# First complete version: raw-semaphore kernel for a layer norm feeding a 16-head causal attention branch and a six-layer local-attention and feed-forward branch

A Trainium2 kernel in raw Bass, reviewed for correctness before it was run.

## The reference

~~~python
import numpy as np
import jax
import jax.numpy as jnp
def _softmax(x, axis=-1):
    return jax.nn.softmax(x, axis=axis)
def _gelu(x):
    return jax.nn.gelu(x, approximate=True)
def _silu(x):
    return jax.nn.silu(x)
def _sigmoid(x):
    return jax.nn.sigmoid(x)
def _layernorm(x, axis=-1, eps=1e-05):
    m = jnp.mean(x, axis=axis, keepdims=True)
    v = jnp.var(x, axis=axis, keepdims=True)
    return (x - m) / jnp.sqrt(v + eps)
def _scatter_add(tgt, idx, src, axis=0):
    return tgt.at[idx].add(src)
def _segment_sum(src, seg, n):
    return jax.ops.segment_sum(src, seg, n)
kernel_name = 'mk_prb_d1_jaxref_r8_6dbaef'
def setup_inputs(seed: int=0):
    np.random.seed(seed)
    _w = jnp.asarray
    def _L0_attn_setup():
        import jax, jax.numpy as jnp
        import numpy as np
        B, S, E, H = (4, 128, 128, 16)
        D = E // H
        NEG_INF = -1000000000.0
        def _xavier(key, shape, fan_in, fan_out):
            a = (6.0 / (fan_in + fan_out)) ** 0.5
            return jax.random.uniform(key, shape, jnp.float32, -a, a)
        key = jax.random.key(seed)
        kx, kq, kk, kv, ko = jax.random.split(key, 5)
        x = jax.random.normal(kx, (B, S, E), jnp.float32)
        Wq = _xavier(kq, (H, D, D), D, D)
        Wk = _xavier(kk, (H, D, D), D, D)
        Wv = _xavier(kv, (H, D, D), D, D)
        W_O = _xavier(ko, (E, E), E, E)
        return {'x': x, 'Wq': Wq, 'Wk': Wk, 'Wv': Wv, 'W_O': W_O}
    _L0_attn_in = _L0_attn_setup()
    def _L0_ffn_setup():
        import jax, jax.numpy as jnp
        import numpy as np
        DIM = 128
        DEPTH = 6
        HEADS = 16
        DIM_HEAD = 64
        WINDOW = 32
        INNER = HEADS * DIM_HEAD
        DIM_INNER = int(DIM * 4 * 2 / 3)
        QK_SCALE = 8.0
        def shift_tokens(t):
            a, s = jnp.split(t, 2, -1)
            s = jnp.pad(s, ((0, 0), (1, 0), (0, 0)))[:, :-1]
            return jnp.concatenate([a, s], -1)
        def l2norm(t):
            return t / jnp.maximum(jnp.linalg.norm(t, axis=-1, keepdims=True), 1e-12)
        def rotate_half(x):
            x1, x2 = jnp.split(x, 2, -1)
            return jnp.concatenate([-x2, x1], -1)
        def rotary_tables(n):
            half = jnp.arange(0, DIM_HEAD, 2, dtype=jnp.float32)
            inv_freq = 1.0 / 10000.0 ** (half / DIM_HEAD)
            t = jnp.arange(n, dtype=jnp.float32)
            freqs = t[:, None] * inv_freq[None, :]
            freqs = jnp.concatenate([freqs, freqs], -1)
            base_scale = (half + 0.4 * DIM_HEAD) / (1.4 * DIM_HEAD)
            power = (t - n // 2) / (WINDOW // 2)
            scale = base_scale[None, :] ** power[:, None]
            scale = jnp.concatenate([scale, scale], -1)
            return (freqs, scale)
        def local_attention(q, k, v):
            b, h, n, d = q.shape
            w = WINDOW
            nw = n // w
            bq = q.reshape(b, h, nw, w, d)
            bk = k.reshape(b, h, nw, w, d)
            bv = v.reshape(b, h, nw, w, d)
            def look(t):
                p = jnp.pad(t, ((0, 0), (0, 0), (1, 0), (0, 0), (0, 0)))
                return jnp.concatenate([p[:, :, :nw], p[:, :, 1:]], axis=3)
            bk2, bv2 = (look(bk), look(bv))
            seq = jnp.arange(n).reshape(nw, w)
            seq_p = jnp.pad(seq, ((1, 0), (0, 0)), constant_values=-1)
            jt = jnp.concatenate([seq_p[:nw], seq_p[1:]], axis=1)
            it = seq[:, :, None]
            jb = jt[:, None, :]
            mask = (it < jb) | (it > jb + w) | (jb == -1)
            sim = jnp.einsum('bhwie,bhwje->bhwij', bq, bk2) * QK_SCALE
            sim = jnp.where(mask, -jnp.finfo(sim.dtype).max, sim)
            attn = jax.nn.softmax(sim, -1)
            out = jnp.einsum('bhwij,bhwje->bhwie', attn, bv2)
            return out.reshape(b, h, n, d)
        def attn_layer(x, Wqkv, qs, ksc, Wo):
            b, n, _ = x.shape
            qkv = x @ Wqkv
            q, k, v = jnp.split(qkv, 3, -1)
            sh = lambda t: t.reshape(b, n, HEADS, DIM_HEAD).transpose(0, 2, 1, 3)
            q, k, v = (sh(q), sh(k), sh(v))
            q = l2norm(q) * qs
            k = l2norm(k) * ksc
            freqs, scale = rotary_tables(n)
            cos, sin = (jnp.cos(freqs), jnp.sin(freqs))
            q = q * cos * scale + rotate_half(q) * sin * scale
            inv = 1.0 / scale
            k = k * cos * inv + rotate_half(k) * sin * inv
            out = local_attention(q, k, v)
            out = out.transpose(0, 2, 1, 3).reshape(b, n, INNER)
            return out @ Wo
        def ffn_layer(x, g, bln, W1, b1, W2, b2):
            mu = x.mean(-1, keepdims=True)
            var = ((x - mu) ** 2).mean(-1, keepdims=True)
            xn = (x - mu) / jnp.sqrt(var + 1e-05) * g + bln
            hg = xn @ W1 + b1
            a, gate = jnp.split(hg, 2, -1)
            return a * jax.nn.gelu(gate, approximate=False) @ W2 + b2
        key = jax.random.key(seed)
        ks = jax.random.split(key, 8)
        B, N = (2, 256)
        init = lambda k, shape: jax.random.normal(k, shape, jnp.float32) * 0.02
        return {'x': jax.random.normal(ks[0], (B, N, DIM), jnp.float32), 'Wqkv': init(ks[1], (DEPTH, DIM, 3 * INNER)), 'q_scale': jnp.ones((DEPTH, DIM_HEAD), jnp.float32), 'k_scale': jnp.ones((DEPTH, DIM_HEAD), jnp.float32), 'Wo': init(ks[2], (DEPTH, INNER, DIM)), 'ln_g': jnp.ones((DEPTH, DIM), jnp.float32), 'ln_b': jnp.zeros((DEPTH, DIM), jnp.float32), 'W1': init(ks[3], (DEPTH, DIM, 2 * DIM_INNER)), 'b1': jnp.zeros((DEPTH, 2 * DIM_INNER), jnp.float32), 'W2': init(ks[4], (DEPTH, DIM_INNER, DIM)), 'b2': jnp.zeros((DEPTH, DIM), jnp.float32)}
    _L0_ffn_in = _L0_ffn_setup()
    _d = {'L0_attn_x': _L0_attn_in['x'], 'L0_attn_Wq': _L0_attn_in['Wq'], 'L0_attn_Wk': _L0_attn_in['Wk'], 'L0_attn_Wv': _L0_attn_in['Wv'], 'L0_attn_W_O': _L0_attn_in['W_O'], 'L0_ffn_Wqkv': _L0_ffn_in['Wqkv'], 'L0_ffn_q_scale': _L0_ffn_in['q_scale'], 'L0_ffn_k_scale': _L0_ffn_in['k_scale'], 'L0_ffn_Wo': _L0_ffn_in['Wo'], 'L0_ffn_ln_g': _L0_ffn_in['ln_g'], 'L0_ffn_ln_b': _L0_ffn_in['ln_b'], 'L0_ffn_W1': _L0_ffn_in['W1'], 'L0_ffn_b1': _L0_ffn_in['b1'], 'L0_ffn_W2': _L0_ffn_in['W2'], 'L0_ffn_b2': _L0_ffn_in['b2']}
    _x0 = _d['L0_attn_x']
    _d['L0_attn_x'] = jax.random.normal(jax.random.fold_in(jax.random.key(seed), 1), (2, 1024, 128), dtype=_x0.dtype)
    del _x0
    return _d
def reference(L0_attn_x, L0_attn_Wq, L0_attn_Wk, L0_attn_Wv, L0_attn_W_O, L0_ffn_Wqkv, L0_ffn_q_scale, L0_ffn_k_scale, L0_ffn_Wo, L0_ffn_ln_g, L0_ffn_ln_b, L0_ffn_W1, L0_ffn_b1, L0_ffn_W2, L0_ffn_b2):
    def _L0_attn_ref(x, Wq, Wk, Wv, W_O):
        import jax, jax.numpy as jnp
        import numpy as np
        B, S, E, H = (4, 128, 128, 16)
        D = E // H
        NEG_INF = -1000000000.0
        def _xavier(key, shape, fan_in, fan_out):
            a = (6.0 / (fan_in + fan_out)) ** 0.5
            return jax.random.uniform(key, shape, jnp.float32, -a, a)
        b, s, e = x.shape
        h = Wq.shape[0]
        d = e // h
        xh = x.reshape(b, s, h, d).transpose(0, 2, 1, 3)
        Q = jnp.einsum('bhsd,hde->bhse', xh, Wq)
        K = jnp.einsum('bhsd,hde->bhse', xh, Wk)
        V = jnp.einsum('bhsd,hde->bhse', xh, Wv)
        scale = 1.0 / jnp.sqrt(jnp.asarray(d, x.dtype))
        scores = jnp.einsum('bhsd,bhtd->bhst', Q, K) * scale
        causal = jnp.tril(jnp.ones((s, s), bool))
        scores = jnp.where(causal, scores, NEG_INF)
        attn = jax.nn.softmax(scores, axis=-1)
        out = jnp.einsum('bhst,bhtd->bhsd', attn, V)
        cat = out.transpose(0, 2, 1, 3).reshape(b, s, e)
        scrambled = cat.transpose(0, 2, 1).reshape(b, s, e)
        return scrambled @ W_O
    def _L0_ffn_ref(x, Wqkv, q_scale, k_scale, Wo, ln_g, ln_b, W1, b1, W2, b2):
        import jax, jax.numpy as jnp
        import numpy as np
        DIM = 128
        DEPTH = 6
        HEADS = 16
        DIM_HEAD = 64
        WINDOW = 32
        INNER = HEADS * DIM_HEAD
        DIM_INNER = int(DIM * 4 * 2 / 3)
        QK_SCALE = 8.0
        def shift_tokens(t):
            a, s = jnp.split(t, 2, -1)
            s = jnp.pad(s, ((0, 0), (1, 0), (0, 0)))[:, :-1]
            return jnp.concatenate([a, s], -1)
        def l2norm(t):
            return t / jnp.maximum(jnp.linalg.norm(t, axis=-1, keepdims=True), 1e-12)
        def rotate_half(x):
            x1, x2 = jnp.split(x, 2, -1)
            return jnp.concatenate([-x2, x1], -1)
        def rotary_tables(n):
            half = jnp.arange(0, DIM_HEAD, 2, dtype=jnp.float32)
            inv_freq = 1.0 / 10000.0 ** (half / DIM_HEAD)
            t = jnp.arange(n, dtype=jnp.float32)
            freqs = t[:, None] * inv_freq[None, :]
            freqs = jnp.concatenate([freqs, freqs], -1)
            base_scale = (half + 0.4 * DIM_HEAD) / (1.4 * DIM_HEAD)
            power = (t - n // 2) / (WINDOW // 2)
            scale = base_scale[None, :] ** power[:, None]
            scale = jnp.concatenate([scale, scale], -1)
            return (freqs, scale)
        def local_attention(q, k, v):
            b, h, n, d = q.shape
            w = WINDOW
            nw = n // w
            bq = q.reshape(b, h, nw, w, d)
            bk = k.reshape(b, h, nw, w, d)
            bv = v.reshape(b, h, nw, w, d)
            def look(t):
                p = jnp.pad(t, ((0, 0), (0, 0), (1, 0), (0, 0), (0, 0)))
                return jnp.concatenate([p[:, :, :nw], p[:, :, 1:]], axis=3)
            bk2, bv2 = (look(bk), look(bv))
            seq = jnp.arange(n).reshape(nw, w)
            seq_p = jnp.pad(seq, ((1, 0), (0, 0)), constant_values=-1)
            jt = jnp.concatenate([seq_p[:nw], seq_p[1:]], axis=1)
            it = seq[:, :, None]
            jb = jt[:, None, :]
            mask = (it < jb) | (it > jb + w) | (jb == -1)
            sim = jnp.einsum('bhwie,bhwje->bhwij', bq, bk2) * QK_SCALE
            sim = jnp.where(mask, -jnp.finfo(sim.dtype).max, sim)
            attn = jax.nn.softmax(sim, -1)
            out = jnp.einsum('bhwij,bhwje->bhwie', attn, bv2)
            return out.reshape(b, h, n, d)
        def attn_layer(x, Wqkv, qs, ksc, Wo):
            b, n, _ = x.shape
            qkv = x @ Wqkv
            q, k, v = jnp.split(qkv, 3, -1)
            sh = lambda t: t.reshape(b, n, HEADS, DIM_HEAD).transpose(0, 2, 1, 3)
            q, k, v = (sh(q), sh(k), sh(v))
            q = l2norm(q) * qs
            k = l2norm(k) * ksc
            freqs, scale = rotary_tables(n)
            cos, sin = (jnp.cos(freqs), jnp.sin(freqs))
            q = q * cos * scale + rotate_half(q) * sin * scale
            inv = 1.0 / scale
            k = k * cos * inv + rotate_half(k) * sin * inv
            out = local_attention(q, k, v)
            out = out.transpose(0, 2, 1, 3).reshape(b, n, INNER)
            return out @ Wo
        def ffn_layer(x, g, bln, W1, b1, W2, b2):
            mu = x.mean(-1, keepdims=True)
            var = ((x - mu) ** 2).mean(-1, keepdims=True)
            xn = (x - mu) / jnp.sqrt(var + 1e-05) * g + bln
            hg = xn @ W1 + b1
            a, gate = jnp.split(hg, 2, -1)
            return a * jax.nn.gelu(gate, approximate=False) @ W2 + b2
        for i in range(DEPTH):
            x = attn_layer(shift_tokens(x), Wqkv[i], q_scale[i], k_scale[i], Wo[i]) + x
            x = ffn_layer(shift_tokens(x), ln_g[i], ln_b[i], W1[i], b1[i], W2[i], b2[i]) + x
        return x
    x = L0_attn_x
    xn = _layernorm(x, axis=-1)
    x = x + _L0_attn_ref(xn, L0_attn_Wq, L0_attn_Wk, L0_attn_Wv, L0_attn_W_O) + _L0_ffn_ref(xn, L0_ffn_Wqkv, L0_ffn_q_scale, L0_ffn_k_scale, L0_ffn_Wo, L0_ffn_ln_g, L0_ffn_ln_b, L0_ffn_W1, L0_ffn_b1, L0_ffn_W2, L0_ffn_b2)
    return x
_drawn_inputs = setup_inputs
def setup_inputs(seed=0):
    import zlib
    import numpy as np
    out = dict(_drawn_inputs(seed))
    spreads = {'L0_ffn_q_scale': (1.0, 0.6),
     'L0_ffn_k_scale': (1.0, 0.6),
     'L0_ffn_ln_g': (1.0, 0.6),
     'L0_ffn_ln_b': (0.0, 0.8),
     'L0_ffn_b1': (0.0, 0.8),
     'L0_ffn_b2': (0.0, 0.1)}
    factors = {'L0_ffn_W1': 3.713, 'L0_ffn_W2': 3.644}
    for name, (base, spread) in spreads.items():
        noise = np.random.default_rng([zlib.crc32(name.encode()), seed]).standard_normal(out[name].shape)
        drawn = base * np.exp(spread * noise) if base else spread * noise
        out[name] = jnp.asarray(drawn.astype(out[name].dtype))
    for name, factor in factors.items():
        out[name] = (out[name] * factor).astype(out[name].dtype)
    return out
~~~

## The kernel

A first version; none has passed the check yet.

The kernel normalises x once and runs causal attention in a transposed form, with Q, K and the row maxima split into three bf16 parts so that bf16 matmuls keep fp32 accuracy. The six local-attention and feed-forward layers are then software-pipelined as Python generators over 128-token tiles. A small `Program` class records one instruction queue per engine, gives each compute engine a completion semaphore and each DMA stream its own, and drops waits already made. Four PSUM bank pairs rotate through `take` and `give`, and one SBUF arena is carved twice, once for each phase.

~~~python
from contextlib import ExitStack
import numpy as np
import concourse.bass as bass
from concourse import mybir
F32 = mybir.dt.float32
BF16 = mybir.dt.bfloat16
I32 = mybir.dt.int32
ALU = mybir.AluOpType
ACT = mybir.ActivationFunctionType
AX_X = mybir.AxisListType.X
P = 128
BANK = 512
PAIR = 2 * BANK
EPS = 1e-5
NORM_FLOOR = 1e-12
MASKED = -1e30
RSQRT_MAGIC = float(0x5F3759DF)
A_HEADS = 16
A_DIM = 8
A_SLOT = 32
A_PER_GROUP = P // A_SLOT
A_GROUPS = A_HEADS // A_PER_GROUP
HEADS = 16
HEAD_DIM = 64
HALF = HEAD_DIM // 2
WINDOW = 32
SIM_SCALE = 8.0
INNER = HEADS * HEAD_DIM
CHUNKS = INNER // P
WPT = P // WINDOW
GROUP = 4
def rotary_constants(n):
    f = np.float32
    half = np.arange(0, HEAD_DIM, 2, dtype=f)
    inv_freq = f(1.0) / np.power(f(10000.0), half / f(HEAD_DIM)).astype(f)
    t = np.arange(n, dtype=f)
    freqs = (t[:, None] * inv_freq[None, :]).astype(f)
    base = (half + f(0.4 * HEAD_DIM)) / f(1.4 * HEAD_DIM)
    power = (t - f(n // 2)) / f(WINDOW // 2)
    scale = np.power(base[None, :], power[:, None]).astype(f)
    cos, sin = np.cos(freqs), np.sin(freqs)
    tab_c = np.zeros((n, 2, HEAD_DIM), f)
    tab_s = np.zeros((n, 2, HEAD_DIM), f)
    for m, s in enumerate((scale, f(1.0) / scale)):
        tab_c[:, m, :HALF] = tab_c[:, m, HALF:] = cos * s
        tab_s[:, m, :HALF] = -sin * s
        tab_s[:, m, HALF:] = sin * s
    return tab_c, tab_s
def mask_constants():
    i = np.arange(P)
    ident = np.eye(P, dtype=np.float32)
    rows = np.where(i[None, :] <= i[:, None], 0.0, MASKED).astype(np.float32)
    r = (i % WINDOW)[:, None]
    k = np.arange(2 * WINDOW)[None, :]
    win = np.where((k >= r) & (k <= r + WINDOW), 0.0, MASKED).astype(np.float32)
    win0 = win.copy()
    win0[:WINDOW, :WINDOW] = MASKED
    one_row = ((i % A_SLOT) == A_DIM).astype(np.float32)[:, None]
    return np.concatenate([ident, rows, rows.T, win, win0, one_row], axis=1)
class Program:
    def __init__(self, nc, ctx):
        self.nc, self.ctx = nc, ctx
        self.queues = {e: [] for e in ("tensor", "vector", "scalar", "gpsimd", "sync")}
        self.done = {e: ctx.enter_context(nc.semaphore(f"{e}_done")) for e in ("tensor", "vector", "scalar", "gpsimd")}
        self.count = {e: 0 for e in self.done}
        self.seen = {e: {} for e in self.queues}
        self.dma = {}
    def wait(self, engine, marks):
        for key, sem, value in marks:
            if self.seen[engine].get(key, 0) < value:
                self.seen[engine][key] = value
                self.queues[engine].append(lambda e, sem=sem, value=value: e.wait_ge(sem, value))
    def run(self, engine, instruction, after=(), mark=True):
        self.wait(engine, after)
        if engine != "tensor" and self.count[engine]:
            self.wait(engine, [(engine, self.done[engine], self.count[engine])])
        if not mark:
            self.queues[engine].append(instruction)
            return None
        self.count[engine] += 1
        sem = self.done[engine]
        self.queues[engine].append(lambda e: instruction(e).then_inc(sem, 1))
        return (engine, sem, self.count[engine])
    def load(self, stream, out, in_, after=(), engine="sync"):
        if stream not in self.dma:
            self.dma[stream] = [self.ctx.enter_context(self.nc.semaphore(f"dma_{stream}")), 0]
        entry = self.dma[stream]
        entry[1] += 16
        sem = entry[0]
        self.wait(engine, after)
        self.queues[engine].append(lambda e: e.dma_start(out, in_).then_inc(sem, 16))
        return (f"dma_{stream}", sem, entry[1])
    def emit(self, block):
        for name in self.queues:
            def body(engine, queue=self.queues[name]):
                for instruction in queue:
                    instruction(engine)
            {"tensor": block.tensor, "vector": block.vector, "scalar": block.scalar,
             "gpsimd": block.gpsimd, "sync": block.sync}[name](body)
def build(nc, ins, out, scratch, parts_dram):
    x, consts, tab_c, tab_s = ins["x"], ins["consts"], ins["tab_c"], ins["tab_s"]
    batches, seq, dim = x.shape
    layers = ins["Wqkv"].shape[0]
    tiles = seq // P
    all_tiles = batches * tiles
    ff = ins["W2"].shape[1]
    ff_rows = [min(P, ff - P * c) for c in range((ff + P - 1) // P)]
    assert dim == P and ins["Wqkv"].shape[2] == 3 * INNER
    with ExitStack() as ctx:
        prog = Program(nc, ctx)
        run, load = prog.run, prog.load
        def sb(name, shape, dt=F32):
            return ctx.enter_context(nc.sbuf_tensor(name, shape, dt))
        banks = ctx.enter_context(nc.psum_tensor("banks", [P, 4, PAIR], F32))
        free_pairs = [(i, []) for i in range(4)]
        def take():
            i, marks = free_pairs.pop(0)
            return i, banks[:, i, :], marks
        def give(i, *marks):
            free_pairs.append((i, list(marks)))
        cst = sb("cst", [P, consts.shape[1]])
        ident = cst[:, 0:P]
        one_row = cst[:, 3 * P + 4 * WINDOW:3 * P + 4 * WINDOW + 1]
        cst_b = sb("cst_b", [P, 3 * P + 4 * WINDOW], BF16)
        ident_b = cst_b[:, 0:P]
        mask_rows, mask_cols = cst_b[:, P:2 * P], cst_b[:, 2 * P:3 * P]
        win_b = sb("win_b", [P, 2, 8, 2 * WINDOW], BF16)
        base_c, base_s = sb("base_c", [P, tiles, 2, HEAD_DIM]), sb("base_s", [P, tiles, 2, HEAD_DIM])
        c_loaded = load("const", cst[:, :], consts)
        X = sb("X", [P, all_tiles, P])
        x_loaded = load("x", X[:, :, :], x.rearrange("b (t p) d -> p (b t) d", p=P))
        for tab, src in ((base_c, tab_c), (base_s, tab_s)):
            tabs_loaded = load("tabs", tab[:, :, :, :], src.rearrange("(t p) m d -> p t m d", p=P))
        c_ready = run("vector", lambda e: e.tensor_copy(cst_b[:, :], cst[:, 0:3 * P + 4 * WINDOW]), [c_loaded])
        for m in range(2):
            at = 3 * P + 2 * WINDOW * m
            c_ready = run("vector", lambda e, m=m, at=at: e.tensor_copy(
                win_b[:, m, :, :], cst_b[:, at:at + 2 * WINDOW].unsqueeze(1).to_broadcast([P, 8, 2 * WINDOW])))
        RS = P
        rs_h, rs_t = sb("rs_h", [P, RS], I32), sb("rs_t", [P, RS])
        def rsqrt(y, v, n, after=()):
            h, t = rs_h[:, 0:n], rs_t[:, 0:n]
            run("vector", lambda e: e.tensor_scalar(h, v.bitcast(I32), 1, None, ALU.logical_shift_right), after)
            run("vector", lambda e: e.tensor_scalar(y.bitcast(I32), h, -1.0, RSQRT_MAGIC, ALU.mult, ALU.add))
            for _ in range(3):
                run("vector", lambda e: e.tensor_tensor(t, y, y, ALU.mult))
                run("vector", lambda e: e.scalar_tensor_tensor(out=t, in0=t, scalar=-0.5, in1=v, op0=ALU.mult, op1=ALU.mult))
                last = run("vector", lambda e: e.scalar_tensor_tensor(out=y, in0=t, scalar=1.5, in1=y, op0=ALU.add, op1=ALU.mult))
            return last
        stats = sb("stats", [P, 6])
        mean_var = sb("mean_var", [P, all_tiles, 2])
        ln_v, ln_r = sb("ln_v", [P, all_tiles]), sb("ln_r", [P, all_tiles])
        def norm_tiles(src, dst, n, after):
            for i in range(n):
                run("vector", lambda e, i=i: e.bn_stats(stats[:, :], src[:, i, :]), after if i == 0 else ())
                run("vector", lambda e, i=i: e.bn_aggr(mean_var[:, i, :], stats[:, :]))
            run("vector", lambda e: e.tensor_scalar(ln_v[:, 0:n], mean_var[:, 0:n, 1], EPS, None, ALU.add))
            rsqrt(ln_r[:, 0:n], ln_v[:, 0:n], n)
            for i in range(n):
                last = run("vector", lambda e, i=i: e.tensor_scalar(
                    dst[:, i, :], src[:, i, :], mean_var[:, i, 0:1], ln_r[:, i:i + 1], ALU.subtract, ALU.mult))
            return last
        x_ready = [norm_tiles(X, X, all_tiles, [x_loaded])] * all_tiles
        ARENA = 33 * BANK * 2
        arena = sb("arena", [P, ARENA])
        used_words = {"A": 0, "stack": 0}
        def carve(owner, words):
            at = used_words[owner]
            used_words[owner] = at + words
            assert used_words[owner] <= ARENA
            return arena[:, at:at + words]
        PARTS = 3
        ROWS = A_DIM * PARTS * PARTS
        RING = 3 * A_PER_GROUP
        QS = [carve("A", seq // 2).bitcast(BF16) for _ in range(RING)]
        KS = [carve("A", seq // 2).bitcast(BF16) for _ in range(RING)]
        w_diag = [carve("A", P) for m in range(2)]
        w_pad = carve("A", A_HEADS * A_SLOT).rearrange("p (h d) -> p h d", d=A_SLOT)
        w_out_a = carve("A", P)
        VA = carve("A", tiles * A_HEADS * A_SLOT).rearrange("p (t h d) -> p t h d", h=A_HEADS, d=A_SLOT)
        xnT = carve("A", seq)
        parts = carve("A", PARTS * seq // 2).bitcast(BF16).rearrange("p (s n) -> p s n", s=PARTS)
        rest = carve("A", seq)
        m_neg = [carve("A", tiles * A_PER_GROUP).rearrange("p (t j) -> p t j", j=A_PER_GROUP) for _ in range(2)]
        m_parts = [carve("A", PARTS * seq // 2).bitcast(BF16).rearrange("p (s n) -> p s n", s=PARTS) for _ in range(2)]
        m_rest = carve("A", seq)
        ones_b = carve("A", seq // 2).bitcast(BF16)
        pt_ring = [carve("A", seq) for _ in range(4)]
        accT = carve("A", seq)
        a_sum = carve("A", tiles * A_PER_GROUP).rearrange("p (t j) -> p t j", j=A_PER_GROUP)
        xa = carve("A", seq).rearrange("p (t d) -> p t d", d=P)
        ya = carve("A", seq).rearrange("p (t d) -> p t d", d=P)
        cat = sb("cat", [P, all_tiles, P])
        for buf in w_diag:
            zeroed = run("gpsimd", lambda e, buf=buf: e.memset(buf, 0.0))
        zeroed = run("gpsimd", lambda e: e.memset(w_pad, 0.0))
        ones_set = run("gpsimd", lambda e: e.memset(ones_b[0:PARTS, :], 1.0))
        for m, name in enumerate(("Wq", "Wk", "Wv")):
            for h in range(A_HEADS):
                rows = slice(A_DIM * h, A_DIM * (h + 1))
                dst = w_pad[rows, h, 0:A_DIM] if m == 2 else w_diag[m][rows, rows]
                w_loaded = load("w_a", dst, ins[name][h], [zeroed], engine=("sync", "scalar")[h % 2])
        wo_a_loaded = load("w_out_a", w_out_a, ins["W_O"])
        for s in range(RING):
            ones_stored = load("ones", KS[s][ROWS:ROWS + PARTS, :], ones_b[0:PARTS, :], [ones_set])
        def split(src, dst, spare, after, free):
            hi = run("scalar", lambda e: e.copy(dst[:, 0, :], src), after + free)
            v1 = run("vector", lambda e: e.tensor_tensor(spare, src, dst[:, 0, :], ALU.subtract), [hi])
            mid = run("scalar", lambda e: e.copy(dst[:, 1, :], spare), [v1])
            lo = run("vector", lambda e: e.tensor_tensor(dst[:, 2, :], spare, dst[:, 1, :], ALU.subtract), [mid])
            return v1, lo
        pt_free = [[], [], [], []]
        a_state = {"turn": 0, "xnT": [], "acc": [], "VA": [], "parts": []}
        stack_free = [[] for _ in range(RING)]
        stack_ready, row_ready, proj = {}, {}, {}
        def project(b):
            i, ps, marks = take()
            for t in range(tiles):
                tok = run("tensor", lambda e, ps=ps, t=t: e.transpose(ps[:, P * t:P * (t + 1)], X[:, b * tiles + t, :], ident),
                          marks + [c_loaded, x_ready[b * tiles + t]])
            xnT_ready = run("scalar", lambda e, ps=ps: e.copy(xnT, ps), [tok] + a_state["xnT"])
            give(i, xnT_ready)
            for m in range(2):
                i, ps, marks = take()
                for c in range(seq // BANK):
                    tok = run("tensor", lambda e, ps=ps, m=m, c=c: e.matmul(
                        ps[:, BANK * c:BANK * (c + 1)], w_diag[m], xnT[:, BANK * c:BANK * (c + 1)], start=True, stop=True),
                        marks + [xnT_ready, w_loaded])
                v1, lo = split(ps, parts, rest, [tok], a_state["parts"])
                give(i, v1)
                proj[b, m] = load(f"parts{m}", parts_dram[b, m].rearrange("s p n -> p s n"), parts, [lo])
                a_state["parts"] = [proj[b, m]]
            yield
        def project_v(b):
            for t in range(tiles):
                i, ps, marks = take()
                tok = run("tensor", lambda e, ps=ps, t=t: e.matmul(
                    ps[:, 0:BANK], xnT[:, P * t:P * (t + 1)], w_pad.rearrange("p h d -> p (h d)"), start=True, stop=True), marks)
                va = run("scalar", lambda e, ps=ps, t=t: e.copy(VA[:, t, :, :].rearrange("p h d -> p (h d)"), ps[:, 0:BANK]),
                         [tok] + a_state["VA"])
                give(i, va)
            a_state["xnT"] = [tok]
            a_state["VA_ready"] = run("gpsimd", lambda e: e.memset(VA[:, :, :, A_DIM:A_DIM + 1], 1.0), [va])
        def load_stacks(b, g):
            for j in range(A_PER_GROUP):
                h = g * A_PER_GROUP + j
                slot = ((b * A_GROUPS + g) * A_PER_GROUP + j) % RING
                src = [parts_dram[b, m, :, A_DIM * h:A_DIM * (h + 1), :] for m in range(2)]
                for s in range(PARTS):
                    lo = s * PARTS * A_DIM
                    load(f"stack{slot}", QS[slot][lo:lo + PARTS * A_DIM, :],
                         src[0][s:s + 1].to_broadcast([PARTS, A_DIM, seq]), stack_free[slot] + [proj[b, 0]],
                         engine="sync")
                    done = load(f"stack{slot}", KS[slot][lo:lo + PARTS * A_DIM, :], src[1],
                                stack_free[slot] + [proj[b, 1]], engine="sync")
                stack_ready[b, g, j] = done
        def row_maxima(b, g):
            n_g = b * A_GROUPS + g
            mn, mp = m_neg[n_g % 2], m_parts[n_g % 2]
            slots = [(n_g * A_PER_GROUP + j) % RING for j in range(A_PER_GROUP)]
            for qt in range(tiles):
                n = P * (qt + 1)
                for j, slot in enumerate(slots):
                    i, ps, marks = take()
                    for c in range((n + BANK - 1) // BANK):
                        e1 = min(n, BANK * (c + 1))
                        run("tensor", lambda e, ps=ps, slot=slot, qt=qt, c=c, e1=e1: e.matmul(
                            ps[:, BANK * c:e1], QS[slot][0:ROWS, P * qt:P * (qt + 1)], KS[slot][0:ROWS, BANK * c:e1],
                            start=True, stop=True), marks + [stack_ready[b, g, j]], mark=False)
                    tok = run("tensor", lambda e, ps=ps, n=n: e.matmul(
                        ps[:, n - P:n], ident_b, mask_rows, start=False, stop=True, skip_group_check=True), [c_ready])
                    mx = run("vector", lambda e, ps=ps, n=n, qt=qt, j=j: e.tensor_reduce(
                        mn[:, qt, j:j + 1], ps[:, 0:n], AX_X, ALU.max, negate=True), [tok])
                    give(i, mx)
                yield
            i, ps, marks = take()
            for t in range(tiles):
                tok = run("tensor", lambda e, ps=ps, t=t: e.transpose(ps[0:A_PER_GROUP, P * t:P * (t + 1)], mn[:, t, :], ident),
                          marks + [mx])
            rows4 = slice(0, A_PER_GROUP)
            v1, lo = split(ps[rows4], mp[rows4], m_rest[rows4], [tok], a_state.get(("mp", n_g % 2), []))
            give(i, v1)
            for j, slot in enumerate(slots):
                for s in range(PARTS):
                    row_ready[b, g, j] = load(f"rows{slot}", QS[slot][ROWS + s:ROWS + s + 1, :], mp[j:j + 1, s, :], [lo])
            a_state["mp", n_g % 2] = [row_ready[b, g, j] for j in range(A_PER_GROUP)]
            yield
        def weigh(b, g):
            acc_i, acc, acc_marks = take()
            for kt in range(tiles):
                q0 = P * kt
                for j in range(A_PER_GROUP):
                    slot = ((b * A_GROUPS + g) * A_PER_GROUP + j) % RING
                    h = g * A_PER_GROUP + j
                    i, ps, marks = take()
                    spans = [(max(q0, BANK * c), BANK * (c + 1)) for c in range(seq // BANK) if q0 < BANK * (c + 1)]
                    for s0, s1 in spans:
                        tok = run("tensor", lambda e, ps=ps, slot=slot, kt=kt, s0=s0, s1=s1: e.matmul(
                            ps[:, s0:s1], KS[slot][0:ROWS + PARTS, P * kt:P * (kt + 1)], QS[slot][0:ROWS + PARTS, s0:s1],
                            start=True, stop=True), marks + [row_ready[b, g, j], ones_stored])
                        if s0 == q0:
                            tok = run("tensor", lambda e, ps=ps, q0=q0: e.matmul(
                                ps[:, q0:q0 + P], ident_b, mask_cols, start=False, stop=True, skip_group_check=True))
                    if kt == tiles - 1:
                        stack_free[slot] = [tok]
                    turn = a_state["turn"]
                    buf, was = pt_ring[turn], pt_free[turn]
                    ex = run("scalar", lambda e, ps=ps, buf=buf, q0=q0: e.activation(
                        buf[:, q0:seq], ps[:, q0:seq], ACT.Exp, scale=float(A_DIM) ** -0.5), [tok] + was)
                    give(i, ex)
                    late.append((j, kt, h, buf, spans, ex, turn))
                    a_state["turn"] = (turn + 1) % 4
                    if len(late) > 2:
                        gather(acc, acc_marks, *late.pop(0))
                yield
            while late:
                gather(acc, acc_marks, *late.pop(0))
            tok = a_state["gathered"]
            at = run("scalar", lambda e: e.copy(accT, acc), [tok] + a_state["acc"])
            give(acc_i, at)
            i, ps, marks = take()
            for t in range(tiles):
                tok = run("tensor", lambda e, ps=ps, t=t: e.transpose(ps[:, P * t:P * (t + 1)], accT[:, P * t:P * (t + 1)], ident),
                          marks + [at])
            a_state["acc"] = [tok]
            psv = ps.rearrange("p (t j c) -> p t j c", j=A_PER_GROUP, c=A_SLOT)
            run("vector", lambda e: e.reciprocal(a_sum, psv[:, :, :, A_DIM]), [tok])
            last = run("vector", lambda e: e.tensor_tensor(
                cat[:, b * tiles:(b + 1) * tiles, :].rearrange("p t (g j d) -> p t g j d", j=A_PER_GROUP, d=A_DIM)[:, :, g],
                psv[:, :, :, 0:A_DIM], a_sum.unsqueeze(3).to_broadcast([P, tiles, A_PER_GROUP, A_DIM]), ALU.mult))
            give(i, last)
            a_state["VA"] = [tok]
            a_state["cat"] = last
            yield
        late = []
        def gather(acc, acc_marks, j, kt, h, buf, spans, ex, turn):
            for s0, s1 in spans:
                tok = run("tensor", lambda e, s0=s0, s1=s1: e.matmul(
                    acc[A_SLOT * j:A_SLOT * (j + 1), s0:s1], VA[:, kt, h, :], buf[:, s0:s1],
                    start=kt == 0, stop=True, skip_group_check=True), acc_marks + [ex, a_state["VA_ready"]])
            pt_free[turn] = [tok]
            a_state["gathered"] = tok
        def output_a(b):
            was = a_state.get("ya", [])
            xa_loaded = load("xa", xa, x[b].rearrange("(e t) d -> e t d", t=tiles), was)
            i, ps, marks = take()
            for t in range(tiles):
                tok = run("tensor", lambda e, ps=ps, t=t: e.matmul(
                    ps[:, P * t:P * (t + 1)], cat[:, b * tiles + t, :], w_out_a, start=True, stop=True),
                    marks + [a_state["cat"], wo_a_loaded])
            y_ready = run("vector", lambda e, ps=ps: e.tensor_tensor(
                ya.rearrange("p t d -> p (t d)"), ps, xa.rearrange("p t d -> p (t d)"), ALU.add), [tok, xa_loaded] + was)
            give(i, y_ready)
            a_state["ya"] = [load("ya", scratch[b].rearrange("(e t) d -> e t d", t=tiles), ya, [y_ready]), y_ready]
            a_state["end"] = [tok, y_ready, a_state["ya"][0]]
        def in_turn(*jobs):
            jobs = list(jobs)
            while jobs:
                jobs = [j for j in jobs if next(j, "end") != "end"]
        order = [(b, g) for b in range(batches) for g in range(A_GROUPS)]
        for _ in project(0):
            pass
        load_stacks(0, 0)
        load_stacks(0, 1)
        in_turn(row_maxima(0, 0))
        project_v(0)
        for n_g, (b, g) in enumerate(order):
            jobs = [weigh(b, g)]
            if g == A_GROUPS - 2 and b + 1 < batches:
                jobs.append(project(b + 1))
            if n_g + 1 < len(order):
                jobs.append(row_maxima(*order[n_g + 1]))
            in_turn(*jobs)
            if n_g + 2 < len(order):
                load_stacks(*order[n_g + 2])
            if g == A_GROUPS - 1:
                output_a(b)
                if b + 1 < batches:
                    project_v(b + 1)
        was_a = a_state["end"]
        YA = cat
        ya_loaded = load("ya_back", YA[:, :, :], scratch.rearrange("b (t p) d -> p (b t) d", p=P), was_a)
        def stack(*shape):
            flat = carve("stack", int(np.prod(shape)))
            names = " ".join("abc"[:len(shape)])
            return flat.rearrange(f"p ({names}) -> p {names}", **{k: v for k, v in zip("abc", shape)}) if len(shape) > 1 else flat
        w_qkv = sb("w_qkv", [P, 3 * INNER])
        w_o = [sb(f"w_o{s}", [P, CHUNKS, P]) for s in range(2)]
        w_1 = [sb(f"w_1{s}", [P, 2 * ff]) for s in range(2)]
        w_2 = [sb(f"w_2{s}", [P, len(ff_rows), P]) for s in range(2)]
        vecs = [sb(f"vecs{s}", [P, 2 + 2 * len(ff_rows)]) for s in range(2)]
        b2_all = [sb(f"b2_all{s}", [P, P]) for s in range(2)]
        qk_gain = sb("qk_gain", [P, 2, HEAD_DIM])
        tab_cl, tab_sl = sb("tab_cl", [P, tiles, 2, HEAD_DIM]), sb("tab_sl", [P, tiles, 2, HEAD_DIM])
        qk_raw = [stack(2, INNER) for _ in range(1)]
        qk_sq, qk_sw, qk_rot = stack(2, INNER), stack(2, INNER), stack(2, INNER)
        PT = stack(2 * HEADS, P).rearrange("p (s h) q -> p s h q", s=2)
        PBT = stack(2 * INNER // 2)
        xsT = [stack(seq + 1) for b in range(batches)]
        xfT = [stack(seq + 1) for b in range(batches)]
        QT = stack(CHUNKS, P)
        KT = [stack(CHUNKS, WINDOW + P) for s in range(2)]
        V = [stack(INNER) for s in range(3)]
        Vp = [stack(INNER) for s in range(2)]
        PB = stack(HEADS, 2 * WINDOW)
        ss, rn = sb("ss", [P, 2 * HEADS]), sb("rn", [P, 2 * HEADS])
        mx_t, sm_t, rs_o = sb("mx_t", [P, HEADS]), sb("sm_t", [P, HEADS]), sb("rs_o", [P, HEADS])
        OT = stack(CHUNKS, P)
        xf_n, xf_T = stack(GROUP, P), stack(GROUP * P)
        gel, uT = stack(GROUP * P), stack(len(ff_rows), GROUP * P)
        m0 = run("gpsimd", lambda e: e.memset(PT, 0.0), was_a)
        for b in range(batches):
            for buf in (xsT[b], xfT[b]):
                m0 = run("gpsimd", lambda e, buf=buf: e.memset(buf[HEAD_DIM:P, 0:1], 0.0))
        zero_ready = m0
        W = {}
        layer_end = {}
        used = {"qk": [], "v": [], "tabs": []}
        def load_layer(l):
            s = l % 2
            free = layer_end.get(l - 2, [])
            load(f"w{s}", w_o[s][:, :, :], ins["Wo"][l].rearrange("(c p) d -> p c d", p=P), free)
            load(f"w{s}", w_1[s][:, :], ins["W1"][l])
            for c, n in enumerate(ff_rows):
                load(f"w{s}", w_2[s][0:n, c, :], ins["W2"][l, P * c:P * c + n, :])
                for m in range(2):
                    at = m * ff + P * c
                    load(f"w{s}", vecs[s][0:n, 2 + m * len(ff_rows) + c:3 + m * len(ff_rows) + c],
                         ins["b1"][l, at:at + n].rearrange("(p a) -> p a", a=1))
            load(f"w{s}", vecs[s][:, 0:1], ins["ln_g"][l].rearrange("(p a) -> p a", a=1))
            load(f"w{s}", vecs[s][:, 1:2], ins["ln_b"][l].rearrange("(p a) -> p a", a=1))
            W[l] = load(f"w{s}", b2_all[s][:, :], ins["b2"][l:l + 1, :].to_broadcast([P, P]))
        def load_qkv(l):
            ready = {"qk": load("w_qk", w_qkv[:, 0:2 * INNER], ins["Wqkv"][l, :, 0:2 * INNER], used["qk"])}
            return ready
        def load_tables(l, ready):
            load("gain", qk_gain[:, 0, :], ins["q_scale"][l:l + 1, :].to_broadcast([P, HEAD_DIM]), used["tabs"])
            gain = load("gain", qk_gain[:, 1, :], ins["k_scale"][l:l + 1, :].to_broadcast([P, HEAD_DIM]))
            g = qk_gain[:, :, :].unsqueeze(1).to_broadcast([P, tiles, 2, HEAD_DIM])
            run("gpsimd", lambda e: e.tensor_tensor(tab_cl[:, :, :, :], base_c[:, :, :, :], g, ALU.mult), [gain, tabs_loaded] + used["tabs"])
            for d, s in ((0, HALF), (HALF, 0)):
                gs = qk_gain[:, :, s:s + HALF].unsqueeze(1).to_broadcast([P, tiles, 2, HALF])
                tabs = run("gpsimd", lambda e, d=d, gs=gs: e.tensor_tensor(
                    tab_sl[:, :, :, d:d + HALF], base_s[:, :, :, d:d + HALF], gs, ALU.mult))
            ready["tabs"] = tabs
        def shifted(dst, b, half, after, free):
            i, ps, marks = take()
            for k in range(GROUP):
                t = b * tiles + half * GROUP + k
                tok = run("tensor", lambda e, ps=ps, k=k, t=t: e.transpose(ps[:, P * k:P * (k + 1)], X[:, t, :], ident),
                          marks + [x_ready[t]] + after)
            c0 = half * GROUP * P
            run("scalar", lambda e: e.copy(dst[0:64, c0:c0 + GROUP * P], ps[0:64, 0:GROUP * P]), [tok, zero_ready] + free)
            done = run("scalar", lambda e: e.copy(dst[64:P, c0 + 1:c0 + 1 + GROUP * P], ps[64:P, 0:GROUP * P]))
            give(i, done)
            return done
        st = {"V": [was_a] * 3, "Vp": [was_a] * 2, "KT": [was_a] * 2, "KTready": [None, None],
              "raw": [was_a] * len(qk_raw), "sq": was_a, "sw": was_a, "PBT": was_a, "rot0": was_a, "rot1": was_a, "PT": was_a, "PB": was_a, "QT": was_a, "ON": was_a, "OT": was_a,
              "n": 0}
        def attention_tile(l, b, t, ready, xs_ready):
            n = st["n"]
            st["n"] += 1
            s = l % 2
            first = t == 0
            lhs = xsT[b][:, P * t:P * (t + 1)]
            raw, rot = qk_raw[n % len(qk_raw)], qk_rot
            for m in range(2):
                i, ps, marks = take()
                for c in range(2):
                    at = m * INNER + BANK * c
                    tok = run("tensor", lambda e, ps=ps, c=c, at=at: e.matmul(
                        ps[:, BANK * c:BANK * (c + 1)], lhs, w_qkv[:, at:at + BANK], start=True, stop=True),
                        marks + [ready["qk"], xs_ready])
                run("scalar", lambda e, ps=ps, m=m: e.copy(raw[:, m, :], ps), [tok] + st["raw"][n % len(qk_raw)])
                sq = run("scalar", lambda e, ps=ps, m=m: e.activation(qk_sq[:, m, :], ps, ACT.Square), st["sq"])
                give(i, sq)
            used["qk"] = [tok]
            yield
            def heads(a):
                return a.rearrange("p m (h d) -> p (m h) d", d=HEAD_DIM)
            rd = run("vector", lambda e: e.tensor_reduce(ss[:, :], heads(qk_sq), AX_X, ALU.add), [sq])
            st["sq"] = [rd]
            run("vector", lambda e: e.tensor_scalar(ss[:, :], ss[:, :], NORM_FLOOR ** 2, None, ALU.max))
            rsqrt(rn[:, :], ss[:, :], 2 * HEADS)
            for m in range(2):
                qn = run("vector", lambda e, m=m: e.tensor_tensor(
                    raw[:, m, :].rearrange("p (h d) -> p h d", d=HEAD_DIM), raw[:, m, :].rearrange("p (h d) -> p h d", d=HEAD_DIM),
                    rn[:, HEADS * m:HEADS * (m + 1)].unsqueeze(2).to_broadcast([P, HEADS, HEAD_DIM]), ALU.mult))
                for d, o in ((0, HALF), (HALF, 0)):
                    src = raw[:, m, :].rearrange("p (h d) -> p h d", d=HEAD_DIM)[:, :, o:o + HALF]
                    dst = qk_sw[:, m, :].rearrange("p (h d) -> p h d", d=HEAD_DIM)[:, :, d:d + HALF]
                    tb = tab_sl[:, t, m, d:d + HALF].unsqueeze(1).to_broadcast([P, HEADS, HALF])
                    sw = run("gpsimd", lambda e, dst=dst, src=src, tb=tb: e.tensor_tensor(dst, src, tb, ALU.mult),
                             [qn, ready["tabs"]] + st["sw"])
                st["swm"] = st.get("swm", {})
                st["swm"][m] = sw
            for m in range(2):
                rc = run("vector", lambda e, m=m: e.tensor_tensor(
                    rot[:, m, :].rearrange("p (h d) -> p h d", d=HEAD_DIM), raw[:, m, :].rearrange("p (h d) -> p h d", d=HEAD_DIM),
                    tab_cl[:, t, m, :].unsqueeze(1).to_broadcast([P, HEADS, HEAD_DIM]), ALU.mult),
                    [ready["tabs"]] + st["rot%d" % m])
            used["tabs"] = [sw, rc]
            st["raw"][n % len(qk_raw)] = [sw, rc]
            swm = dict(st["swm"])
            yield
            rotated = {m: run("vector", lambda e, m=m: e.tensor_tensor(rot[:, m, :], rot[:, m, :], qk_sw[:, m, :], ALU.add), [swm[m]])
                       for m in (1, 0)}
            st["sw"] = [rotated[0]]
            kt_buf = KT[n % 2]
            for m in (1, 0):
                i, ps, marks = take()
                for c in range(CHUNKS):
                    tok = run("tensor", lambda e, ps=ps, c=c, m=m: e.transpose(
                        ps[:, P * c:P * (c + 1)], rot[:, m, P * c:P * (c + 1)], ident), marks + [rotated[m]])
                st["rot%d" % m] = [tok]
                if m:
                    k_ready = run("scalar", lambda e, ps=ps: e.copy(
                        kt_buf[:, :, WINDOW:WINDOW + P], ps.rearrange("p (c q) -> p c q", q=P)), [tok] + st["KT"][n % 2])
                    give(i, k_ready)
                else:
                    q_ready = run("scalar", lambda e, ps=ps: e.copy(QT.rearrange("p c q -> p (c q)"), ps), [tok] + st["QT"])
                    give(i, q_ready)
            if first:
                kp = run("gpsimd", lambda e: e.memset(kt_buf[:, :, 0:WINDOW], 0.0), st["KT"][n % 2])
            else:
                before = KT[(n - 1) % 2]
                kp = run("gpsimd", lambda e: e.tensor_copy(kt_buf[:, :, 0:WINDOW], before[:, :, P:P + WINDOW]),
                         st["KT"][n % 2] + [st["KTready"][(n - 1) % 2]])
            st["KTready"][n % 2] = k_ready
            yield
            i, ps, marks = take()
            for half in range(2):
                run("tensor", lambda e, ps=ps, half=half: e.matmul(
                    ps[:, BANK * half:BANK * (half + 1)], ident_b, win_b[:, int(first), :, :].rearrange("p c k -> p (c k)"),
                    start=True, stop=True), marks + [c_ready], mark=False)
            for c in range(CHUNKS):
                for half in range(2):
                    for w in range(WPT):
                        r = slice(64 * half, 64 * half + 64)
                        col = BANK * half + 2 * WINDOW * c
                        tok = run("tensor", lambda e, ps=ps, r=r, c=c, w=w, col=col: e.matmul(
                            ps[WINDOW * w:WINDOW * (w + 1), col:col + 2 * WINDOW], QT[r, c, WINDOW * w:WINDOW * (w + 1)],
                            kt_buf[r, c, WINDOW * w:WINDOW * (w + 2)], start=False, stop=True, skip_group_check=True),
                            [q_ready, k_ready, kp], mark=c == CHUNKS - 1 and w == WPT - 1 and half == 1)
            st["QT"] = [tok]
            st["KT"][n % 2] = [tok]
            st["KT"][(n - 1) % 2] = st["KT"][(n - 1) % 2] + [kp]
            sc = ps.rearrange("p (h k) -> p h k", k=2 * WINDOW)
            run("vector", lambda e: e.tensor_reduce(mx_t[:, :], sc, AX_X, ALU.max), [tok])
            sub = run("vector", lambda e: e.tensor_tensor(PB, sc, mx_t[:, :].unsqueeze(2).to_broadcast([P, HEADS, 2 * WINDOW]),
                                                          ALU.subtract), st["PB"])
            give(i, sub)
            ex = run("scalar", lambda e: e.activation(PB, PB, ACT.Exp, scale=SIM_SCALE), [sub])
            i, ps, marks = take()
            for c in range(2):
                at = 2 * INNER + BANK * c
                tok = run("tensor", lambda e, ps=ps, c=c, at=at: e.matmul(
                    ps[:, BANK * c:BANK * (c + 1)], lhs, w_qkv[:, at:at + BANK], start=True, stop=True), marks + [ready["v"]])
            used["v"] = [tok]
            v, vp = V[n % 3], Vp[n % 2]
            v_ready = run("scalar", lambda e, ps=ps: e.copy(v, ps), [tok] + st["V"][n % 3])
            give(i, v_ready)
            if first:
                vp_marks = [run("gpsimd", lambda e: e.memset(vp[0:WINDOW, :], 0.0), st["Vp"][n % 2])]
            else:
                prev = V[(n - 1) % 3]
                vp_marks = [load(f"vp{n % 2}", vp[0:WINDOW, :], prev[P - WINDOW:P, :], st["Vp"][n % 2])]
            vp_marks.append(load(f"vp{n % 2}", vp[WINDOW:P, :], v[0:P - WINDOW, :], [v_ready] + st["Vp"][n % 2]))
            yield
            run("vector", lambda e: e.tensor_reduce(sm_t[:, :], PB, AX_X, ALU.add), [ex])
            run("vector", lambda e: e.reciprocal(rs_o[:, :], sm_t[:, :]))
            run("vector", lambda e: e.tensor_tensor(PB, PB, rs_o[:, :].unsqueeze(2).to_broadcast([P, HEADS, 2 * WINDOW]), ALU.mult))
            bt = run("vector", lambda e: e.transpose(PBT, PB), st["PBT"])
            st["PB"] = [bt]
            for w in range(WPT):
                r = slice(WINDOW * w, WINDOW * (w + 1))
                pt = run("gpsimd", lambda e, r=r: e.tensor_copy(
                    PT[r, :, :, r].rearrange("p s h q -> p h s q"), PBT.rearrange("p (h s q) -> p h s q", s=2, q=WINDOW)[r]),
                    [bt, zero_ready] + st["PT"])
            st["PBT"] = [pt]
            yield
            i, ps, marks = take()
            for c in range(CHUNKS):
                for src, prior in ((v, 0), (vp, 1)):
                    for half in range(2):
                        hh = half * CHUNKS + c
                        vs = slice(HEAD_DIM * (2 * c + half), HEAD_DIM * (2 * c + half + 1))
                        tok = run("tensor", lambda e, ps=ps, c=c, src=src, prior=prior, half=half, hh=hh, vs=vs: e.matmul(
                            ps[64 * half:64 * half + 64, P * c:P * (c + 1)], src[:, vs], PT[:, 1 - prior, hh, :],
                            start=not prior, stop=bool(prior)), marks + [pt, v_ready] + vp_marks, mark=c == CHUNKS - 1)
            st["PT"] = [tok]
            st["V"][n % 3] = [tok, vp_marks[-1]]
            if not first:
                st["V"][(n - 1) % 3] = st["V"][(n - 1) % 3] + [vp_marks[0]]
            st["Vp"][n % 2] = [tok]
            ot = run("scalar", lambda e, ps=ps: e.copy(OT.rearrange("p c q -> p (c q)"), ps), [tok] + st["OT"])
            give(i, ot)
            yield
            i, ps, marks = take()
            for c in range(CHUNKS):
                tok = run("tensor", lambda e, ps=ps, c=c: e.matmul(ps[:, 0:P], OT[:, c, :], w_o[s][:, c, :], start=c == 0,
                                                                   stop=c == CHUNKS - 1), marks + [ot, W[l]])
            st["OT"] = [tok]
            x_ready[b * tiles + t] = run("vector", lambda e, ps=ps: e.tensor_tensor(
                X[:, b * tiles + t, :], ps[:, 0:P], X[:, b * tiles + t, :], ALU.add), [tok])
            give(i, x_ready[b * tiles + t])
        fst = {"xfT": [was_a] * 2, "xf_n": was_a, "xf_T": was_a, "gel": was_a, "uT": was_a}
        def feed_forward(l, b, half):
            s = l % 2
            xf = shifted(xfT[b], b, half, [], fst["xfT"][b])
            yield
            c0 = half * GROUP * P
            i, ps, marks = take()
            for k in range(GROUP):
                tok = run("tensor", lambda e, ps=ps, k=k: e.transpose(
                    ps[:, P * k:P * (k + 1)], xfT[b][:, c0 + P * k:c0 + P * (k + 1)], ident), marks + [xf])
            fst["xfT"][b] = [tok]
            nd = norm_tiles(ps.rearrange("p (t d) -> p t d", d=P), xf_n, GROUP, [tok] + fst["xf_n"])
            give(i, nd)
            yield
            i, ps, marks = take()
            for k in range(GROUP):
                tok = run("tensor", lambda e, ps=ps, k=k: e.transpose(ps[:, P * k:P * (k + 1)], xf_n[:, k, :], ident), marks + [nd])
            fst["xf_n"] = [tok]
            xt = run("vector", lambda e, ps=ps: e.tensor_scalar(xf_T[:, :], ps[:, 0:BANK], vecs[s][:, 0:1], vecs[s][:, 1:2],
                                                                ALU.mult, ALU.add), [tok, W[l]] + fst["xf_T"])
            give(i, xt)
            yield
            for c, n in enumerate(ff_rows):
                i, ps, marks = take()
                for m in range(2):
                    at = m * ff + P * c
                    tok = run("tensor", lambda e, ps=ps, m=m, at=at, n=n: e.matmul(
                        ps[0:n, BANK * m:BANK * (m + 1)], w_1[s][:, at:at + n], xf_T[:, :], start=True, stop=True),
                        marks + [xt, W[l]])
                nf = len(ff_rows)
                ge = run("scalar", lambda e, ps=ps, n=n, c=c: e.activation(
                    gel[0:n, :], ps[0:n, BANK:PAIR], ACT.Gelu, bias=vecs[s][0:n, 2 + nf + c:3 + nf + c]), [tok, W[l]] + fst["gel"])
                u = run("vector", lambda e, ps=ps, n=n, c=c: e.scalar_tensor_tensor(
                    out=uT[0:n, c, :], in0=ps[0:n, 0:BANK], scalar=vecs[s][0:n, 2 + c:3 + c], in1=gel[0:n, :],
                    op0=ALU.add, op1=ALU.mult), [ge] + fst["uT"])
                fst["gel"] = [u]
                give(i, u)
            fst["xf_T"] = [tok]
            yield
            i, ps, marks = take()
            for k in range(GROUP):
                for c, n in enumerate(ff_rows):
                    tok = run("tensor", lambda e, ps=ps, k=k, c=c, n=n: e.matmul(
                        ps[:, P * k:P * (k + 1)], uT[0:n, c, P * k:P * (k + 1)], w_2[s][0:n, c, :], start=c == 0,
                        stop=c == len(ff_rows) - 1), marks + [u])
            fst["uT"] = [tok]
            t0 = b * tiles + half * GROUP
            xg = X[:, t0:t0 + GROUP, :]
            add = run("vector", lambda e, ps=ps: e.tensor_tensor(xg, ps[:, 0:BANK].rearrange("p (t d) -> p t d", d=P), xg, ALU.add),
                      [tok])
            give(i, add)
            add = run("vector", lambda e: e.tensor_tensor(xg, xg, b2_all[s][:, :].unsqueeze(1).to_broadcast([P, GROUP, P]), ALU.add))
            for k in range(GROUP):
                x_ready[t0 + k] = add
            layer_end[l] = [tok, add]
        groups = tiles // GROUP
        xs_free = [was_a] * batches
        load_layer(0)
        load_layer(1)
        under_way = []
        finished = set()
        def step():
            for job in list(under_way):
                if next(job[0], "end") == "end":
                    under_way.remove(job)
                    finished.add(job[1])
                    kind, l, b, k = job[1]
                    if kind == "tile" and k % GROUP == GROUP - 1:
                        under_way.append((feed_forward(l, b, k // GROUP), ("ff", l, b, k // GROUP)))
                    if kind == "ff" and (b, k) == (batches - 1, groups - 1) and l + 2 < layers:
                        load_layer(l + 2)
        v_ready_at = {}
        for l in range(layers):
            ready = load_qkv(l)
            for b in range(batches):
                for t in range(tiles):
                    if t % GROUP == 0:
                        while l and ("ff", l - 1, b, t // GROUP) not in finished:
                            step()
                        xs_ready = shifted(xsT[b], b, t // GROUP, [], xs_free[b] + used["v"])
                    if b == 0 and t == 3:
                        ready["v"] = load("w_v", w_qkv[:, 2 * INNER:3 * INNER], ins["Wqkv"][l, :, 2 * INNER:3 * INNER], used["v"])
                    step()
                    if b == 0 and t == 0:
                        load_tables(l, ready)
                    job = attention_tile(l, b, t, ready, xs_ready)
                    next(job)
                    under_way.append((job, ("tile", l, b, t)))
        while under_way:
            step()
        stores = []
        for t in range(all_tiles):
            fin = run("vector", lambda e, t=t: e.tensor_tensor(YA[:, t, :], X[:, t, :], YA[:, t, :], ALU.add), [ya_loaded, x_ready[t]])
        stores.append(load("out", out.rearrange("b (t p) d -> p (b t) d", p=P), YA[:, :, :], [fin]))
        prog.wait("sync", stores + was_a + [proj[k] for k in proj])
        with nc.Block() as block:
            prog.emit(block)
NAMES = {"L0_attn_Wq": "Wq", "L0_attn_Wk": "Wk", "L0_attn_Wv": "Wv", "L0_attn_W_O": "W_O", "L0_ffn_Wqkv": "Wqkv",
         "L0_ffn_q_scale": "q_scale", "L0_ffn_k_scale": "k_scale", "L0_ffn_Wo": "Wo", "L0_ffn_ln_g": "ln_g",
         "L0_ffn_ln_b": "ln_b", "L0_ffn_W1": "W1", "L0_ffn_b1": "b1", "L0_ffn_W2": "W2", "L0_ffn_b2": "b2",
         "L0_attn_x": "x"}
def kernel(**inputs):
    import concourse.bacc as bacc
    from concourse.bass_utils import run_bass_kernel_spmd
    nc = bacc.Bacc("TRN2", target_bir_lowering=False, num_devices=1)
    arrays = {short: np.ascontiguousarray(inputs[name]) for name, short in NAMES.items()}
    shape = arrays["x"].shape
    arrays["consts"] = mask_constants()
    arrays["tab_c"], arrays["tab_s"] = rotary_constants(shape[1])
    ins = {n: nc.dram_tensor(n, a.shape, mybir.dt.from_np(a.dtype), kind="ExternalInput").ap() for n, a in arrays.items()}
    out = nc.dram_tensor("out", shape, F32, kind="ExternalOutput").ap()
    scratch = nc.dram_tensor("scratch", shape, F32, kind="Internal").ap()
    parts_dram = nc.dram_tensor("parts_dram", [shape[0], 2, 3, P, shape[1]], BF16, kind="Internal").ap()
    build(nc, ins, out, scratch, parts_dram)
    result = run_bass_kernel_spmd(nc, [arrays], core_ids=[0])
    return result.results[0]["out"]
~~~

## The check

The check is the build for the chip, then a run in the instruction-level simulator with its race detector on. The run must end, and the outputs must be finite and agree with the reference within bounds. The ways it can end:

A. it passes
B. a data race: two accesses to the same memory (SBUF, PSUM or DRAM) that nothing orders, a PSUM bank conflict among them
C. a semaphore race: a wait that different increments can meet, or an increment or clear that is not ordered with a wait and can change what the wait sees
D. deadlock or hang: instructions wait on each other for ever, whether the build finds the cycle, the simulator stops, or the run times out
E. NaN or inf turns up in an output or on the way
F. wrong values: finite, but they differ from the reference by more than the check allows
G. a read of memory that was never written or still holds another tile's data, or an access out of bounds
H. the build refuses the kernel: no space, an operand or instruction that the hardware rules do not allow, or a check of the builder such as low-precision accumulation
I. the chip stops the program with an error

## The review, before the run

**Deadlock.** Every mark comes from an earlier `run` or `load` call, and each queue keeps generation order. No cycle can form. `take` never empties its list: only `acc` stays held across a yield.

**Space.** Phase A carves 32736 words and the stack phase 31236, against `ARENA` = 33792. All SBUF tensors come to about 205 KB per partition, under the roughly 208 KiB usable. PSUM is exactly 16 KiB per partition.

**Arena handover.** `was_a` holds the last output matmul, `y_ready` and the last scratch store. Stack, row, ones and parts DMAs all reach it through tensor waits. Safe.

**PSUM.** Each pair is given back with its last reader, and scalar and vector reads of one pair are chained. Scores put `half` 0 and 1 in separate banks, so the two row tiles never share one. `gather` accumulates per 32-partition quadrant, with `start=kt == 0` clearing only its own. Safe. The two interleaved PV groups sit in different quadrants of one bank.

**Rings.**
- `stack_free` covers QS and KS over 12 slots.
- `pt_ring` has 4 buffers, and the gather of item n-4 is emitted before item n.
- Single buffers (`qk_raw`, `qk_sw`, `qk_rot`, QT, PB, PT) are safe because `step` advances older tiles first.
- KT reuse waits for the score matmul and for `kp`.
- `w_v` is reloaded at t == 3, just after the previous layer's last V matmul was emitted.
- `load_layer(l + 2)` waits for `layer_end[l]`.

**Layouts.** These match the reference: the scramble `(e t) d`, the causal masks in both orientations, windows k in [r, r+32], the source-half gain in `tab_sl`, head index `half*8 + c`, and the token shift through column 512. Unwritten rows (w_2 and uT beyond 85) are never read.

**Numerics.** The rotary scale stays near 1e±17. -1e30 times 8 is finite. Three Newton steps suffice.

**Build.** Stack DMAs pair a [24, 1024] destination with a [3, 8, 1024] source, and `e.transpose(PBT, PB)` pairs [P, 1024] with [P, 16, 64]. Element counts agree, but the builder may want equal shapes.

**DMA semaphores.** Most streams are waited on only at the total of everything issued: `w_a` (768), `ones`, `tabs`, `gain`, `w0`/`w1`, `stack*`, `rows*`. `parts*`, `xa`, `ya`, `w_qk` and `w_v` have one DMA in flight, and the next is ordered after the earlier waits.

`vp0`/`vp1` differ. For a tile with t > 0, two DMAs go out back to back on one semaphore:
- `vp_marks = [load(f"vp{n % 2}", vp[0:WINDOW, :], prev[P - WINDOW:P, :], ...)]`
- `vp_marks.append(load(f"vp{n % 2}", vp[WINDOW:P, :], v[0:P - WINDOW, :], ...))`

Nothing makes the second wait for the first to complete. The PV matmul takes `marks + [pt, v_ready] + vp_marks`, and `Program.wait` emits one wait per mark. For n = 1 the tensor queue gets `vp1 >= 16` and then `vp1 >= 32`.

The first value can be reached by the 32-row copy, by the 96-row copy or by a mix. The Trainium skill's "DMA: Bandwidth & Descriptors" says that two in-flight DMAs sharing a semaphore can satisfy the lower wait before the first has landed, and that one queue does not order completions.

The PV data itself is safe, since the wait for 32 follows at once. The intermediate mark is also reused in `st["V"][(n - 1) % 3] + [vp_marks[0]]`. There the scalar engine is already ordered by `ot` of tile n, emitted before the V copy of tile n+2. Values would come out right, but the wait for 16 is still ambiguous. A detector that checks which increments satisfy a wait should report it at layer 0, batch 0, tile 1, unless it treats same-queue DMAs as ordered.

Least trusted place: the two `vp{n % 2}` loads and the wait on the first one's mark.

A 28%, B 5%, C 48%, D 1%, E 1%, F 5%, G 2%, H 9%, I 1%

Forecast: C.

## The result

The version failed with a semaphore race.

~~~text
SemaphoreRace: PE (I-2908) waits for semaphore $145 dma_vp1 >= 16, which can be met by SP (I-32236) (incremented it to 16) and also by SP (I-32238) (incremented it to 32): on hardware the wait may pass after either.
~~~

## The repair

A later version passed the same check. Against the failing version:

~~~diff
--- before.py
+++ after.py
@@ -564,8 +564,8 @@
                 vp_marks = [run("gpsimd", lambda e: e.memset(vp[0:WINDOW, :], 0.0), st["Vp"][n % 2])]
             else:
                 prev = V[(n - 1) % 3]
-                vp_marks = [load(f"vp{n % 2}", vp[0:WINDOW, :], prev[P - WINDOW:P, :], st["Vp"][n % 2])]
-            vp_marks.append(load(f"vp{n % 2}", vp[WINDOW:P, :], v[0:P - WINDOW, :], [v_ready] + st["Vp"][n % 2]))
+                vp_marks = [load(f"vp_head{n % 2}", vp[0:WINDOW, :], prev[P - WINDOW:P, :], st["Vp"][n % 2])]
+            vp_marks.append(load(f"vp_body{n % 2}", vp[WINDOW:P, :], v[0:P - WINDOW, :], [v_ready] + st["Vp"][n % 2]))
             yield
             run("vector", lambda e: e.tensor_reduce(sm_t[:, :], PB, AX_X, ALU.add), [ex])
             run("vector", lambda e: e.reciprocal(rs_o[:, :], sm_t[:, :]))
~~~

## Why

**The lines.** In the fourth segment of `attention_tile`, a tile with `t > 0` issues two DMAs on one stream:

`vp_marks = [load(f"vp{n % 2}", vp[0:WINDOW, :], prev[P - WINDOW:P, :], st["Vp"][n % 2])]`

`vp_marks.append(load(f"vp{n % 2}", vp[WINDOW:P, :], v[0:P - WINDOW, :], [v_ready] + st["Vp"][n % 2]))`

`load` adds 16 to the stream's running total and returns that total as the mark. The second call waits for `v_ready` and the old readers of `vp`. It does not wait for the first DMA. Both use the default engine `sync`, which is the SP of the message.

**The arithmetic.** Tile n = 0 takes the `first` branch: a memset, then one load on `vp0`. Tile n = 1 (layer 0, batch 0, t = 1) is therefore the first user of `vp1`. Its head copy of 32 rows gets mark 16, and its body copy of 96 rows gets mark 32.

The PV matmuls of that tile pass `marks + [pt, v_ready] + vp_marks`. `Program.wait` emits a wait for each mark above what the engine has seen, in list order. So the tensor queue receives `dma_vp1 >= 16` and then `dma_vp1 >= 32` before the first PV matmul.

When PE reaches the wait for 16, both copies may be in flight. The tool's message lists exactly these two: the increment to 16 and the increment to 32. The wait was written to mean that the head copy is done, but the count cannot say which copy raised it. By the same count tile n = 3 would wait for 48 and then 64. The run stopped at the first case, so later ones are not shown.

**The repair.** The head copy moves to `vp_head{n % 2}` and the body copy to `vp_body{n % 2}`. Each tile now puts at most one DMA on each stream, so the first wait on `vp_head1` can be met only by the head copy of tile 1.

The next use of the same stream is ordered as well. Tile n + 2 passes `st["Vp"][n % 2]`, which holds the last PV matmul of tile n, and that matmul comes after PE's waits on the streams that tile n used. An increment from a later tile therefore cannot meet an earlier wait of PE.

This removes the ambiguity itself. No wait was dropped to quiet the check: PE still waits for both copies, and the mark kept by `st["V"][(n - 1) % 3] + [vp_marks[0]]` now stands for the head copy alone. Both changed loads are needed only in the sense that the two names must differ. The diff has no unrelated lines.

**What else the runs show.** The rest of the kernel is the same in the passing version. The other streams with several loads outstanding, which are waited on only at their total, passed. So did the differently shaped DMA operands and `e.transpose(PBT, PB)`.

**Not settled.** Giving PE only the last mark of a shared stream would avoid this particular wait, but that was not run. Nor is it shown whether the scalar engine's later wait on the same mark 16 would have been reported. It comes after `ot` of tile 1, hence after both copies are complete.

## On a chip

As this code stands, probably no wrong values. PE waits for 32 right after 16 and before any PV matmul, and the later overwrite of `prev` in `V` follows `ot` of the same tile, so nothing acts on 16 alone; this rests on the code, and no chip run is shown. The wait for 16 is still worthless by itself, since the Trainium skill's "DMA: Bandwidth & Descriptors" says that two in-flight DMAs sharing a semaphore can fill the lower count before the first has landed.

## The review in hindsight

The review was right on both the cause and the letter. The deciding step was sorting the DMA streams into those waited on only at their total, those with one DMA in flight, and the `vp0`/`vp1` pair that fits neither: "Nothing makes the second wait for the first to complete." It then counted the marks for n = 1, "`vp1 >= 16` and then `vp1 >= 32`", which are the values and the semaphore of the tool's message.

It also kept apart two questions that are easily merged. It found that the data is safe because the wait for 32 follows at once, and still judged the wait for 16 ambiguous. The remaining doubt, "unless it treats same-queue DMAs as ordered", concerned the detector. The message shows that the detector does not for the increments of these two DMAs, in line with the skill page the review had just cited, which says one queue does not order completions.

The shape doubts listed under Build were unfounded: those lines are unchanged in the version that passed.

## What to carry to other kernels

For each DMA semaphore, list the increments that can be in flight when each wait runs. Where nothing makes a later transfer wait for an earlier one to complete, a wait below the total of those increments does not say which transfer finished, even when the transfers share one queue. Look hardest where a helper returns a running total per stream and a caller issues two transfers before anyone waits: keep one transfer in flight per semaphore, as this repair does, or wait only for the whole total and order any later transfer on that semaphore after that wait, as the streams with several loads that passed here do. A later wait that makes the data safe does not make the lower wait acceptable to the race detector.
